# A change to a kernel

A Trainium2 kernel in raw Bass. Each change is traced through the code before it is run; then its result is given, and at the end why.

## The inputs

From the reference program:

~~~python
kernel_name = 'mk_conv_attn_hybrid_d2_conv_nchw384_bd3b13'
~~~

The reference program's inputs, by name, type and shape:

~~~text
x: float32 [8, 384, 32, 32]
L0_conv_norm_w: float32 [384]
L0_conv_in_proj_w: float32 [768, 384]
L0_conv_conv1d_w: float32 [384, 4]
L0_conv_conv1d_b: float32 [384]
L0_conv_x_proj_w: float32 [56, 384]
L0_conv_dt_proj_w: float32 [384, 24]
L0_conv_dt_proj_b: float32 [384]
L0_conv_A_log: float32 [384, 16]
L0_conv_D_param: float32 [384]
L0_conv_out_proj_w: float32 [384, 384]
L0_conv_scale_mod: float32 [1]
L0_conv_dw_w: float32 [384, 3, 3]
L0_conv_dw_b: float32 [384]
L0_conv_res_scale: float32 [1]
L1_attn_Wq: float32 [384, 384]
L1_attn_bq: float32 [384]
L1_attn_Wk: float32 [384, 384]
L1_attn_bk: float32 [384]
L1_attn_Wv: float32 [384, 384]
L1_attn_bv: float32 [384]
L1_attn_Wo: float32 [384, 384]
L1_attn_bo: float32 [384]
L1_ffn_c_fc_1: float32 [1536, 32]
L1_ffn_c_fc_2: float32 [1, 12]
L1_ffn_c_proj_1: float32 [32, 1536]
L1_ffn_c_proj_2: float32 [12, 1]
~~~

## The kernel

This version passes the check below. Parts that the changes do not touch are left out, as marked.

~~~python
from contextlib import ExitStack
import concourse.bass as bass
from concourse import mybir
F32 = mybir.dt.float32
BF16 = mybir.dt.bfloat16
ALU = mybir.AluOpType
ACT = mybir.ActivationFunctionType
AX = mybir.AxisListType.X
NB, C, HH, WW = 8, 384, 32, 32
L = HH * WW
KT = C // 128
HALF = L // 2
NS = 16
NTAP = 4
RANK = 24
NH, DH = 6, 64
QT = L // 128
FF = 1536
NF = FF // 128
KI = 32
WP = WW + 2
UP = L + 2 * (NTAP - 1)
ROWS = 2 * NS * KT
DROWS = NS * KT
VK = KT - 1
VROWS = 2 * NS * VK
(V_NW, V_CB, V_DTB, V_D, V_DWB, V_BQ, V_BK, V_BV, V_BO) = range(9)
V_CW, V_DW, V_A = 9, 13, 22
NV = V_A + NS
GROUPS = []
for _h in range(0, NH, 2):
    for _g in (_h, _h + 1):
        GROUPS += [[(_g, QT - 1, 0)]] + [[(_g, i, 0), (_g, QT - 2 - i, 128 * (i + 1))] for i in range(QT // 2 - 1)]
    GROUPS.append([(_h, QT // 2 - 1, 0), (_h + 1, QT // 2 - 1, HALF)])
NG = len(GROUPS)
NPJ = 20
FGRP = 3
NFG = NF // FGRP
ITEMS = (
    [("step_in", k, 0.5) for k in range(KT)] + [("step_log", 0, 1.0)] + [("step_sum", k, 0.4) for k in range(KT)]
    + [("ln_mean", 0, 0.8), ("ln_var", 0, 0.9), ("ln_scale", 0, 0.9)]
    + [("proj", t, 0.75) for t in range(NPJ)]
    + [x for p in range(NG + 1) for x in (("scores", p, 0.9), ("values", p, 0.9))]
    + [("ctx_t", g, 0.4) for g in range(6)]
    + [("wo", t, 0.75) for t in range(6)]
    + [("ln_mean", 1, 0.8), ("ln_var", 1, 0.9), ("ln_scale", 1, 0.9), ("mlp_in", 0, 1.5)]
    + [x for c in range(2) for x in [("mlp", c * (NFG + 1) + q, 1.6) for q in range(NFG + 1)] + [("mlp_out", c, 0.7)]]
    + [("next_square", 0, 0.8), ("next_mean", 0, 1.0), ("next_norm", 0, 1.0)]
)
def slots():
    total = sum(w for _, _, w in ITEMS)
    out, at = [[] for _ in range(ROWS)], 0.0
    for kind, n, w in ITEMS:
        out[min(ROWS - 1, int(at * ROWS / total))].append((kind, n))
        at += w
    return out
SLOTS = slots()
NEXT = ("next_square", "next_mean", "next_norm")
STEP = ("step_in", "step_log", "step_sum")
ALONE = [(kind, n) for kind, n, _ in ITEMS if kind not in NEXT + STEP]
def beside(r, layer1, more):
    return [(kind, n) for kind, n in SLOTS[r] if kind in STEP or layer1 and (more or kind not in NEXT)]
def hybrid_block(nc, x, chan, scal, k128, k32, w_in, w_x, w_dt, w_out, wq, wk, wv, wo, fc1, fc2, pr1, pr2, kept, out):
    with ExitStack() as ctx:
        def sb(name, shape, dt=F32):
            return ctx.enter_context(nc.sbuf_tensor(name, shape, dt))
        def sem(name):
            return ctx.enter_context(nc.semaphore(name))
        vec = sb("vec", [128, KT, NV])
        consts = sb("consts", [128, 256])
        ident, ones_c = consts[:, 0:128], consts[:, 128:256]
# ... lines 72 to 94 left out
        hb = [sb(f"hb{i}", [128, L]) for i in range(3)]
        b_sb = sb("b_sb", [128, L])
        bc3 = [sb(f"bc3_{d}", [96, L], BF16) for d in range(2)]
        narrow = sb("narrow", [128, L])
        xr = narrow[0:KI, :]
        dtr = [narrow[32:32 + RANK, :], narrow[96:96 + RANK, :]]
        rr = narrow[64:64 + KI, :]
        early = du_f[:, 0, 0:256]
# ... lines 103 to 107 left out
        prob = sb("prob", [128, L])
        pt = sb("pt", [128, L])
        def tiled(area):
            return area[:, 0:KT * L].rearrange("p (k t) -> p k t", k=KT)
# ... lines 112 to 114 left out
        uc_f = tiled(area2)
        xnext, xsq, rstd = tiled(area2), tiled(area1), prob
        gate = du_f
        soft = [[dA[0], dA[1], b_sb], [tiled(area1)[:, k, :] for k in range(KT)]]
        uc = [uc_f, uc_b]
        du = [du_f, uc_b]
        xn1, xn2 = tiled(xn_area), tiled(area1)
        sq_of = [tiled(area0), tiled(area2)]
        lnx_of = [xn1, xn2]
        qT, kT, ctxT = tiled(area0), tiled(area1), tiled(area0)
        vtok = area2[:, :].rearrange("p (j c) -> p j c", j=QT)
        ctxk = xn_area[:, :].rearrange("p (j c) -> p j c", j=QT)
        hid = area0[:, 0:2 * FGRP * HALF].rearrange("p (s f t) -> p s f t", s=2, f=FGRP)
        pB = ctx.enter_context(nc.psum_tensor("pB", [128, L], F32))
        pC = ctx.enter_context(nc.psum_tensor("pC", [128, L], F32))
        pW = ctx.enter_context(nc.psum_tensor("pW", [128, 4, HALF], F32))
        pS = pW[:, 0:2, :].rearrange("p b t -> p (b t)")
        pT = pW[:, 2:4, :].rearrange("p b t -> p (b t)")
        dt_bank = [pB, pC, pS, pT, pS, pT]
        consts_in, prep_act, prep_dve, prep_pe, prep_pool = (
            sem(n) for n in ("consts_in", "prep_act", "prep_dve", "prep_pe", "prep_pool"))
        x_in, xn_in, win_in, out_dma, kept_out, kept_in = (
            sem(n) for n in ("x_in", "xn_in", "win_in", "out_dma", "kept_out", "kept_in"))
        pad_zero, sq_ready, ms_ready, ms_log, rstd_ready, xn_ready, ip_ready, ip_evac = (
            sem(n) for n in ("pad_zero", "sq_ready", "ms_ready", "ms_log", "rstd_ready", "xn_ready", "ip_ready",
                             "ip_evac"))
        dw_step, dwt_ready, dwp_step, sig_ready, loc_ready, xres_ready, cv_step, uc_ready = (
            sem(n) for n in ("dw_step", "dwt_ready", "dwp_step", "sig_ready", "loc_ready", "xres_ready", "cv_step", "uc_ready"))
        xd_ready, xd_evac, split_step, yd_ready = (sem(n) for n in ("xd_ready", "xd_evac", "split_step", "yd_ready"))
        dt_ready, relu_done, sp_abs, sp_exp, sp_ready, delta_ready, du_ready = (
            sem(n) for n in ("dt_ready", "relu_done", "sp_abs", "sp_exp", "sp_ready", "delta_ready", "du_ready"))
# ... lines 146 to 157 left out
        def at(per, b, n):
            v = b * per + n
            return max(v, 0) if isinstance(v, int) else v
        def latest(b):
            return min(b, NB - 1) if isinstance(b, int) else b
        def samples(eng, iteration):
            iteration(0, True, False, True)
            with eng.Fori(1, NB - 1) as b:
                iteration(b, True, True, True)
            iteration(NB - 1, True, True, False)
            iteration(NB, False, True, False)
        def rows():
            return [(r, r // DROWS, r % DROWS // KT, r % KT) for r in range(ROWS)]
        def flow(d, ap):
            return ap if d == 0 else ap[:, ::-1]
        block = ctx.enter_context(nc.Block())
        @block.sync
        def _(sp):
            def load_next(b):
                sp.dma_start(xnext, x[b].rearrange("(k p) t -> p k t", p=128)).then_inc(xn_in, 16)
            sp.dma_start(ip_w, w_in.rearrange("(k p) e -> p k e", p=128)).then_inc(win_in, 16)
            load_next(0)
            for dst, src in ((vec[:, :, :], chan.rearrange("(k p) v -> p k v", p=128)),
# ... lines 181 to 194 left out
                sp.dma_start(dst, src).then_inc(consts_in, 16)
            def iteration(b, layer0, layer1, more):
                if layer0:
                    sp.wait_ge(xa_ready, at(6, b, 0))
# ... lines 199 to 224 left out
        NCONST = 17 * 16
        @block.tensor
        def _(pe):
# ... lines 228 to 236 left out
            def project(bank, w, cols, src, toks, done):
                for k in range(KT):
                    mm = pe.matmul(bank, w[:, k, cols], src[:, k, toks], start=(k == 0), stop=(k == KT - 1))
                mm.then_inc(done, 1)
            def in_project(b, part):
                if part == 0:
                    pe.wait_ge(xn_ready, at(3, b, 3))
                    pe.wait_ge(rstd_ready, at(1, b, 1))
                    pe.wait_ge(win_in, 16 if isinstance(b, int) else at(16, b, 0))
                else:
                    pe.wait_ge(xa_ready, at(6, b, 0))
                for t in range(6 * part, 6 * part + 6):
                    m, c = t // 2, t % 2
                    if t % 6 >= 4:
                        pe.wait_ge(ip_evac, at(12, b, t - 3))
                    elif t >= 6:
                        pe.wait_ge(ip_evac, at(12, b, 6))
                    for k in range(KT):
                        mm = pe.matmul(pW[:, t % 4, :], ip_w[:, k, 128 * m:128 * m + 128],
                                       xnp[:, k, 1 + 16 * c:17 + 16 * c, 1:1 + WW],
                                       start=(k == 0), stop=(k == KT - 1))
                    mm.then_inc(ip_ready, 1)
            def average(bank, src, toks, done):
                for k in range(KT):
                    mm = pe.matmul(bank, ones_c, src[:, k, toks], start=(k == 0), stop=(k == KT - 1))
                mm.then_inc(done, 1)
            def step_size(b, d, k):
                g = KT * d + k
                pe.wait_ge(xd_evac, at(4, b, 2 + 2 * d))
                if g < 2:
                    pe.wait_ge(m2_done, at(ROWS, b, 0))
                    pe.wait_ge(bsb_ready, at(2 * NS, b, 0))
                if g >= 4:
                    pe.wait_ge(relu_done, at(6, b, g - 1))
                    pe.wait_ge(sp_abs, at(6, b, g - 1))
                for c in range(2):
                    mm = pe.matmul(dt_bank[g][:, c * HALF:(c + 1) * HALF], dt_w[d][:, 128 * k:128 * k + 128],
                                   dtr[d][:, c * HALF:(c + 1) * HALF], start=True, stop=True)
                mm.then_inc(dt_ready, 1)
            def spread(b, d, n, bank, row, done):
                for c in range(2):
                    mm = pe.matmul(bank[:, c * HALF:(c + 1) * HALF], sel_bf[0:96, row:row + 1].broadcast_to([96, 128]),
                                   bc3[d][:, c * HALF:(c + 1) * HALF], start=True, stop=True)
                mm.then_inc(done, 1)
            def spread_b(b, d, n):
                if n == 0:
                    pe.wait_ge(split_step, at(10, b, 5 * (d + 1)))
                if d == 0 and n == 0:
                    pe.wait_ge(relu_done, at(6, b, 2))
                    pe.wait_ge(sp_abs, at(6, b, 2))
                else:
                    pe.wait_ge(m1_done, at(VROWS, b, VK * (NS * d + n)))
                spread(b, d, n, pB, n, b_ready)
            def spread_c(b, d, n):
                if d or n:
                    pe.wait_ge(m2_done, at(ROWS, b, DROWS * d + KT * n))
                spread(b, d, n, pC, NS + n, c_ready)
            def item(kind, n, b):
# ... lines 295 to 297 left out
                elif kind == "ln_mean":
                    for c in range(2):
                        if n == 0:
                            pe.wait_ge(xa_ready, at(6, a, 6))
                            pe.wait_ge(relu_done, at(6, latest(b), 6))
                            pe.wait_ge(sp_abs, at(6, latest(b), 6))
                        else:
                            pe.wait_ge(wo_add, at(6, a, 6))
# ... lines 306 to 386 left out
                    def hidden():
                        pe.wait_ge(xr_evac, at(2, a, 2))
                        if g:
                            pe.wait_ge(h_ready, at(2 * NFG, a, g))
                        if q == 0 and c:
                            pe.wait_ge(x2_ready, at(2, a, c))
                        for f in range(FGRP):
                            ft = FGRP * q + f
                            mm = pe.matmul(pW[:, f, :], fc_w[:, 128 * ft:128 * ft + 128], xr[:, toks],
                                           start=True, stop=True)
                        mm.then_inc(fc_ready, 1)
# ... lines 398 to 408 left out
                elif kind == "mlp_out":
# ... lines 410 to 413 left out
                    mm.then_inc(fo_ready, 1)
                elif kind == "next_mean":
                    pe.wait_ge(x2_ready, at(2, b, 0))
                    pe.wait_ge(xd_evac, at(4, b + 1, 0))
                    pe.wait_ge(sq_ready, at(3, b + 1, 3))
                    for c in range(2):
                        average(pW[:, c, :], xsq, slice(c * HALF, (c + 1) * HALF), ms_ready)
            def iteration(b, layer0, layer1, more):
                if layer0:
                    if isinstance(b, int) and b == 0:
                        item("next_mean", 0, -1)
                        in_project(0, 0)
                    in_project(b, 1)
                    pe.wait_ge(ip_evac, at(12, b, 12))
                    for d in range(2):
                        if d == 1:
                            step_size(b, 0, 0)
                            step_size(b, 0, 1)
                        pe.wait_ge(uc_ready, at(6, b, 3 * d + 3))
                        for c in range(2):
                            for k in range(KT):
                                mm = pe.matmul(pW[0:56, 2 * d + c, :], xp_w[:, k, :],
                                               uc[d][:, k, c * HALF:(c + 1) * HALF], start=(k == 0), stop=(k == KT - 1))
                        mm.then_inc(xd_ready, 1)
                if layer0:
                    step_size(b, 0, 2)
                    spread_b(b, 0, 0)
                    for r, d, n, k in rows():
                        for kind, i in beside(r, layer1, more):
                            item(kind, i, b)
                        if k == 1 and r + KT < ROWS:
                            spread_b(b, (r + KT) // DROWS, (n + 1) % NS)
                        if k == 0:
                            spread_c(b, d, n)
                    if more:
                        if not layer1:
                            item("next_mean", 0, b)
                        in_project(b + 1, 0)
# ... lines 452 to 466 left out
        @block.scalar
        def _(act):
            act.wait_ge(consts_in, NCONST)
            act.wait_ge(prep_pool, 3)
            act.activation(vec[:, :, V_A:V_A + NS], vec[:, :, V_A:V_A + NS], ACT.Exp).then_inc(prep_act, 1)
            act.copy(ident_bf[:, :], ident)
            act.copy(causal_bf[:, :], early[:, 0:128])
            act.copy(sel_bf[:, :], early[:, 128:160]).then_inc(prep_act, 1)
            act.wait_ge(prep_dve, 1)
            def soft_abs(b, d, k):
                if d == 0:
                    act.wait_ge(scan_done, at(ROWS, b, 0))
                    act.wait_ge(m1p_done, at(2 * NS, b, 0))
                    act.wait_ge(delta_ready, at(6, b, 0))
                else:
                    act.wait_ge(cv_step, at(24, b, 24))
                act.wait_ge(dt_ready, at(6, b, 3 * d + k + 1))
                act.activation(soft[d][k][:, :], dt_bank[KT * d + k][:, :], ACT.Abs,
                               bias=vec[:, k, V_DTB:V_DTB + 1]).then_inc(sp_abs, 1)
            def soft_exp(b, d, k):
                act.wait_ge(sp_abs, at(6, b, 3 * d + k + 1))
                act.activation(soft[d][k][:, :], soft[d][k][:, :], ACT.Exp, scale=-1.0).then_inc(sp_exp, 1)
            def soft_log(b, d, k):
                act.wait_ge(sp_exp, at(6, b, 3 * d + k + 1))
                act.activation(soft[d][k][:, :], soft[d][k][:, :], ACT.Ln, bias=1.0).then_inc(sp_ready, 1)
            def decay(b, r):
                d, k = r // DROWS, r % KT
                n = r % DROWS // KT
                act.wait_ge(scan_done, at(ROWS, b, r - 1))
                if r % DROWS < KT:
                    act.wait_ge(delta_ready, at(6, b, 3 * d + 3))
                act.activation(dA[r % 2][:, :], delta[d][:, k, :], ACT.Exp,
                               scale=vec[:, k, V_A + n:V_A + n + 1]).then_inc(da_ready, 1)
            def tap(b, j):
                if j == 0:
                    act.wait_ge(xn_ready, at(3, b, 3))
                    act.wait_ge(m1p_done, at(2 * NS, b, 0))
                    act.wait_ge(y_done, at(ROWS, b, 0))
                if j > 2:
                    act.wait_ge(dwp_step, at(8, b, j - 2))
                win = xnp[:, VK, j // 3:j // 3 + HH, j % 3:j % 3 + WW]
                dst = gate[:, VK, :] if j == 0 else hb[j % 2][:, :]
                act.activation(dst.rearrange("p (h w) -> p h w", w=WW), win, ACT.Identity,
                               bias=vec[:, VK, V_DWB:V_DWB + 1] if j == 0 else 0.0,
                               scale=vec[:, VK, V_DW + j:V_DW + j + 1]).then_inc(dwt_ready, 1)
            def copy_u(b):
                for t in range(6):
                    m, c = t // 2, t % 2
                    act.wait_ge(ip_ready, at(12, b, t + 1))
                    act.wait_ge(pad_zero, at(6, b, 6))
                    act.copy(up[:, m, NTAP - 1 + c * HALF:NTAP - 1 + (c + 1) * HALF], pW[:, t % 4, :])\
                        .then_inc(ip_evac, 1)
                    if t >= 3:
                        tap(b, t - 3)
            def copy_b(b, d, n):
                act.wait_ge(b_ready, at(2 * NS, b, NS * d + n + 1))
                act.wait_ge(m1p_done, at(2 * NS, b, NS * d + n))
                if d == 0 and n == 0:
                    act.wait_ge(delta_ready, at(6, b, 3))
                act.copy(b_sb[:, :], pB[:, :]).then_inc(bsb_ready, 1)
            def item(kind, n, b, early):
                a = b - 1
                if kind == "step_in" and not early:
                    soft_abs(b, 1, n)
                    soft_exp(b, 1, n)
                elif kind == "step_log" and early:
                    for k in range(KT):
                        soft_log(b, 1, k)
                elif kind == "ln_var" and early:
                    for c in range(2):
                        if n == 0:
                            act.wait_ge(du_ready, at(6, latest(b), 3))
                        act.wait_ge(ln_xc, at(4, a, 2 * n + c + 1))
                        toks = slice(c * HALF, (c + 1) * HALF)
                        act.activation(sq_of[n][:, :, toks], lnx_of[n][:, :, toks], ACT.Square).then_inc(ln_sq, 1)
                elif kind == "ln_scale" and early:
                    for c in range(2):
                        act.wait_ge(ln_var, at(4, a, 2 * n + c + 1))
                        act.activation(prob[:, c * HALF:(c + 1) * HALF], pW[:, 2 * c + 1, :], ACT.Ln,
                                       bias=eps5).then_inc(ln_log, 1)
                    for c in range(2):
                        act.wait_ge(ln_log, at(4, a, 2 * n + c + 1))
                        act.activation(prob[:, c * HALF:(c + 1) * HALF], prob[:, c * HALF:(c + 1) * HALF], ACT.Exp,
                                       scale=-0.5).then_inc(ln_rs, 1)
                elif kind == "proj" and not early:
                    act.wait_ge(pj_ready, at(NPJ, a, n + 1))
                    act.wait_ge(ln_var, at(4, a, 2))
                    bank = pW[:, n % 4, :]
                    if n < 12:
                        m, c = n % 6 // 2, n % 2
                        toks = slice(c * HALF, (c + 1) * HALF)
                        if n >= 6:
                            act.wait_ge(delta_ready, at(6, latest(b), 6))
                        if n < 6:
                            ev = act.activation(qT[:, m, toks], bank, ACT.Identity, bias=bq_s[:, m:m + 1], scale=0.125)
# ... lines 562 to 566 left out
                elif kind == "values" and early:
                    if n:
                        g = n - 1
                        for half in range(2):
                            act.wait_ge(tr_ready, at(2 * NG, a, 2 * g + half + 1))
                            if g:
                                act.wait_ge(pv_done, at(NG, a, g))
                            act.copy(pt[:, half * HALF:(half + 1) * HALF], pW[:, 2 + half, :]).then_inc(pt_ready, 1)
                    if n < NG:
                        act.wait_ge(nmax_ready, at(NG, a, n + 1))
# ... lines 577 to 588 left out
                elif kind == "ctx_t" and not early:
                    m, c = n // 2, n % 2
                    act.wait_ge(ct_ready, at(6, a, n + 1))
                    act.activation(ctxT[:, m, c * HALF:(c + 1) * HALF], pW[:, n % 4, :], ACT.Identity,
                                   bias=vec[:, m, V_BV:V_BV + 1]).then_inc(ct_evac, 1)
                elif kind == "mlp_in" and not early:
                    for c in range(2):
                        act.wait_ge(xr_ready, at(2, a, c + 1))
                        act.copy(xr[:, c * HALF:(c + 1) * HALF], pW[0:KI, c, :]).then_inc(xr_evac, 1)
                elif kind == "mlp" and not early:
                    c, q = n // (NFG + 1), n % (NFG + 1)
# ... lines 600 to 605 left out
                    else:
                        act.wait_ge(r_done, at(2 * NFG, a, g))
                        act.copy(rr[:, c * HALF:(c + 1) * HALF], pW[0:KI, 3, :]).then_inc(r_evac, 1)
                elif kind == "next_square" and early:
                    act.wait_ge(xn_in, at(16, b + 1, 16))
                    act.wait_ge(xr_ready, at(2, b, 0))
                    act.wait_ge(cv_step, at(24, b + 1, 0))
                    for k in range(KT):
                        act.activation(xsq[:, k, :], xnext[:, k, :], ACT.Square).then_inc(sq_ready, 1)
                elif kind == "next_mean" and not early:
                    act.wait_ge(ms_ready, at(2, b + 1, 2))
                    act.wait_ge(tr_ready, at(2 * NG, b, 0))
                    act.activation(rstd[:, :], pS, ACT.Ln, bias=eps6).then_inc(ms_log, 1)
                    act.wait_ge(ms_log, at(1, b + 1, 1))
                    act.activation(rstd[:, :], rstd[:, :], ACT.Exp, scale=-0.5).then_inc(rstd_ready, 1)
            def iteration(b, layer0, layer1, more):
                if layer0:
                    if isinstance(b, int) and b == 0:
                        item("next_square", 0, -1, True)
                        item("next_mean", 0, -1, False)
                        copy_u(0)
                    for t in range(6, 12):
                        m, c = t // 2 - 3, t % 2
                        act.wait_ge(ip_ready, at(12, b, t + 1))
                        act.wait_ge(yz_ready, at(3, b, 0))
                        act.activation(zs[:, m, c * HALF:(c + 1) * HALF], pW[:, t % 4, :], ACT.Silu).then_inc(ip_evac, 1)
                        tap(b, t - 3)
                    for k in range(KT):
                        if k < VK:
                            act.wait_ge(dw_step, at(9 * VK, b, 8 * VK + k + 1))
                        else:
                            act.wait_ge(dwp_step, at(8, b, 8))
                        act.activation(gate[:, k, :], gate[:, k, :], ACT.Sigmoid).then_inc(sig_ready, 1)
                    for d in range(2):
                        for k in range(KT):
                            act.wait_ge(cv_step, at(24, b, 12 * d + 9 + k + 1))
                            act.activation(uc[d][:, k, :], uc[d][:, k, :], ACT.Silu,
                                           bias=vec[:, k, V_CB:V_CB + 1]).then_inc(uc_ready, 1)
                        act.wait_ge(xd_ready, at(2, b, d + 1))
                        act.wait_ge(dwp_step, at(8, b, 8))
                        act.copy(hb[d][0:32, :], pW[0:32, 2 * d:2 * d + 2, :].rearrange("p b t -> p (b t)"))\
                            .then_inc(xd_evac, 1)
                        act.copy(dtr[d], pW[32:56, 2 * d:2 * d + 2, :].rearrange("p b t -> p (b t)"))\
                            .then_inc(xd_evac, 1)
                        if d == 0:
                            soft_abs(b, 0, 0)
                            soft_abs(b, 0, 1)
                    soft_abs(b, 0, 2)
                    for k in range(KT):
                        soft_exp(b, 0, k)
                    for k in range(KT):
                        soft_log(b, 0, k)
                    copy_b(b, 0, 0)
                    decay(b, 0)
                    for r, d, n, k in rows():
                        for kind, i in beside(r, layer1, more):
                            item(kind, i, b, True)
# ... lines 663 to 668 left out
                    if more:
                        if not layer1:
                            item("next_square", 0, b, True)
                            item("next_mean", 0, b, False)
# ... lines 673 to 679 left out
        def _(dve):
# ... lines 681 to 695 left out
            def relu(b, d, k):
                dve.wait_ge(sp_abs, at(6, b, 3 * d + k + 1))
                if d == 0:
                    dve.wait_ge(da_ready, at(ROWS, b, 0))
                else:
                    dve.wait_ge(kept_out, at(16, b, 16))
                dve.tensor_scalar(delta[d][:, k, :], dt_bank[KT * d + k][:, :], vec[:, k, V_DTB:V_DTB + 1], 0.0,
                                  ALU.add, ALU.max).then_inc(relu_done, 1)
            def soft_sum(b, d, k):
                dve.wait_ge(relu_done, at(6, b, 3 * d + k + 1))
                dve.wait_ge(sp_ready, at(6, b, 3 * d + k + 1))
                dve.tensor_tensor(delta[d][:, k, :], delta[d][:, k, :], soft[d][k][:, :], ALU.add)\
                   .then_inc(delta_ready, 1)
            def times_u(b, d, k):
                dve.wait_ge(delta_ready, at(6, b, 3 * d + k + 1))
                if d == 0:
                    dve.wait_ge(m1_done, at(VROWS, b, 0))
                    dve.wait_ge(m1p_done, at(2 * NS, b, 0))
                    dve.wait_ge(xres_ready, at(3, b, 3))
                else:
                    dve.wait_ge(yd_ready, at(6, b, 6))
                dve.tensor_tensor(du[d][:, k, :], delta[d][:, k, :], uc[d][:, k, :], ALU.mult).then_inc(du_ready, 1)
            def depthwise(b, lo, hi):
                for step in range(lo, hi):
# ... lines 720 to 723 left out
                    if j == 0:
                        dve.wait_ge(xn_ready, at(3, b, k + 1))
                        dve.tensor_scalar(acc, win, w, vec[:, k, V_DWB:V_DWB + 1], ALU.mult, ALU.add)\
                           .then_inc(dw_step, 1)
# ... lines 728 to 731 left out
            def finish(b, t):
                m, c = t // 2, t % 2
                toks = slice(c * HALF, (c + 1) * HALF)
                dve.wait_ge(op_ready, at(6, b, t + 1))
                dve.wait_ge(kept_in, at(16, b, 16))
                dve.wait_ge(out_dma, at(16, b, 0))
                dve.scalar_tensor_tensor(out=xa[:, m, toks], in0=pW[:, t % 4, :], scalar=g_col,
                                         in1=xres[:, m, toks], op0=ALU.mult, op1=ALU.add).then_inc(xa_ready, 1)
            def causal(b, lo, hi):
                for step in range(lo, hi):
                    d, j, k = step // 12, step % 12 // KT, step % KT
                    off = j if d == 0 else 2 * (NTAP - 1) - j
                    src, w = up[:, k, off:off + L], vec[:, k, V_CW + j:V_CW + j + 1]
                    if j == 0:
                        dve.wait_ge(ip_evac, at(12, b, 2 * k + 2))
                        dve.wait_ge(xn_ready, at(3, b, 3))
                        dve.wait_ge(m1_done, at(VROWS, b, 0))
                        dve.wait_ge(m1p_done, at(2 * NS, b, 0))
                        dve.tensor_scalar(uc[d][:, k, :], src, w, None, ALU.mult).then_inc(cv_step, 1)
                    else:
                        dve.wait_ge(cv_step, at(24, b, step - 2))
                        dve.scalar_tensor_tensor(out=uc[d][:, k, :], in0=src, scalar=w, in1=uc[d][:, k, :],
                                                 op0=ALU.mult, op1=ALU.add).then_inc(cv_step, 1)
            def split(b, d):
                low = hb[2][0:32, 0:HALF].bitcast(BF16)
                rest, parts = hb[d][0:32, :], bc3[d]
                dve.wait_ge(xd_evac, at(4, b, 2 * d + 1))
                dve.wait_ge(c_ready, at(2 * NS, b, 0))
                dve.tensor_copy(parts[0:32, :], rest).then_inc(split_step, 1)
                dve.wait_ge(split_step, at(10, b, 5 * d + 1))
                dve.tensor_tensor(rest, rest, parts[0:32, :], ALU.subtract).then_inc(split_step, 1)
                dve.wait_ge(split_step, at(10, b, 5 * d + 2))
                dve.tensor_copy(low, rest).then_inc(split_step, 1)
                dve.wait_ge(split_step, at(10, b, 5 * d + 3))
                dve.tensor_tensor(parts[64:96, :], rest, low, ALU.subtract).then_inc(split_step, 1)
                dve.tensor_copy(parts[32:64, :], low).then_inc(split_step, 1)
            def skip(b, d):
                for k in range(KT):
                    dve.wait_ge(uc_ready, at(6, b, 3 * d + k + 1))
                    dcol = vec[:, k, V_D:V_D + 1]
                    if d == 0:
                        dve.wait_ge(op_ready, at(6, b, 0))
                        dve.tensor_scalar(y[:, k, :], uc[0][:, k, :], dcol, None, ALU.mult).then_inc(yd_ready, 1)
                    else:
                        dve.wait_ge(yd_ready, at(6, b, k + 1))
                        dve.scalar_tensor_tensor(out=y[:, k, :], in0=uc[1][:, k, :], scalar=dcol,
                                                 in1=y[:, k, :], op0=ALU.mult, op1=ALU.add).then_inc(yd_ready, 1)
            def input_row(b, r, n, k, d):
                if k == 0:
                    dve.wait_ge(bsb_ready, at(2 * NS, b, NS * d + n + 1))
                dve.wait_ge(y_done, at(ROWS, b, r - 2))
                if n == 0:
                    dve.wait_ge(du_ready, at(6, b, 3 * d + k + 1))
                    dve.wait_ge(split_step, at(10, b, 10))
                dve.tensor_tensor(hb[r % 3][:, :], du[d][:, k, :], pB[:, :], ALU.mult).then_inc(m1_done, 1)
            def scan_row(b, r, n, k, d):
                dve.wait_ge(da_ready, at(ROWS, b, r + 1))
                if k < VK:
                    dve.wait_ge(m1_done, at(VROWS, b, VK * (NS * d + n) + k + 1))
                else:
                    dve.wait_ge(m1p_done, at(2 * NS, b, NS * d + n + 1))
                buf = hb[r % 3]
                dve.tensor_tensor_scan(flow(d, buf[:, :]), flow(d, dA[r % 2][:, :]), flow(d, buf[:, :]), 0.0,
                                       ALU.mult, ALU.add).then_inc(scan_done, 1)
            def output_row(b, r, n, k, d):
                if k == 0:
                    dve.wait_ge(c_ready, at(2 * NS, b, NS * d + n + 1))
                dve.wait_ge(scan_done, at(ROWS, b, r + 1))
                dve.tensor_tensor(hb[r % 3][:, :], hb[r % 3][:, :], pC[:, :], ALU.mult).then_inc(m2_done, 1)
            def item(kind, n, b, early):
                a = b - 1
                if kind == "step_in" and not early:
                    relu(b, 1, n)
                elif kind == "step_sum" and not early:
                    soft_sum(b, 1, n)
                    times_u(b, 1, n)
                elif kind == "ln_mean" and not early:
                    for c in range(2):
                        toks = slice(c * HALF, (c + 1) * HALF)
                        if n == 0:
                            dve.wait_ge(ip_ready, at(12, latest(b), 12))
                        dve.wait_ge(ln_mean, at(4, a, 2 * n + c + 1))
                        dve.tensor_tensor(lnx_of[n][:, :, toks], xa[:, :, toks],
                                          pW[:, 2 * c:2 * c + 1, :].broadcast_to([128, KT, HALF]),
                                          ALU.subtract).then_inc(ln_xc, 1)
                elif kind == "values" and early and n < NG:
                    dve.wait_ge(s_ready, at(NG, a, n + 1))
                    if n >= 2:
# ... lines 820 to 847 left out
                elif kind == "next_norm" and early:
# ... lines 849 to 855 left out
                    for k in range(KT):
                        dve.scalar_tensor_tensor(out=xnp[:, k, 1:1 + HH, 1:1 + WW],
                                                 in0=xnext[:, k, :].rearrange("p (h w) -> p h w", w=WW),
                                                 scalar=vec[:, k, V_NW:V_NW + 1],
                                                 in1=rstd[:, :].rearrange("p (h w) -> p h w", w=WW),
                                                 op0=ALU.mult, op1=ALU.mult).then_inc(xn_ready, 1)
            def iteration(b, layer0, layer1, more):
                if layer0:
                    if isinstance(b, int) and b == 0:
                        item("next_norm", 0, -1, True)
                    depthwise(b, 0, 12)
                    for t in range(6):
                        if not (isinstance(b, int) and b == 0):
                            finish(b - 1, t)
                        if t < 3:
                            depthwise(b, 12 + 2 * t, 14 + 2 * t)
                        else:
                            causal(b, t - 3, t - 2)
                    causal(b, 3, 24)
                    for k in range(KT):
                        dve.wait_ge(sig_ready, at(3, b, k + 1))
                        acc = gate[:, k, :].rearrange("p (h w) -> p h w", w=WW)
                        dve.scalar_tensor_tensor(out=acc, in0=acc, scalar=rs_col, in1=xnp[:, k, 1:1 + HH, 1:1 + WW],
                                                 op0=ALU.mult, op1=ALU.mult).then_inc(loc_ready, 1)
                    split(b, 0)
                    for k in range(KT):
                        relu(b, 0, k)
                    skip(b, 0)
                    skip(b, 1)
                    split(b, 1)
                    for k in range(KT):
                        soft_sum(b, 0, k)
                    for k in range(KT):
                        times_u(b, 0, k)
                    before = None
                    for r, d, n, k in rows():
                        for kind, i in beside(r, layer1, more):
                            item(kind, i, b, True)
                        if k < VK:
# ... lines 895 to 917 left out
        def _(pool):
            pool.memset(small[0:1, 32:33], 1.0).then_inc(prep_pool, 1)
            pool.memset(narrow[:, :], 0.0).then_inc(prep_pool, 1)
            pool.memset(stat[:, :, :], 0.0).then_inc(prep_pool, 1)
            def item(kind, n, b):
                a = b - 1
                if kind == "ln_scale":
                    for c in range(2):
                        toks = slice(c * HALF, (c + 1) * HALF)
                        pool.wait_ge(ln_rs, at(4, a, 2 * n + c + 1))
                        pool.tensor_tensor(lnx_of[n][:, :, toks], lnx_of[n][:, :, toks],
                                           prob[:, c * HALF:(c + 1) * HALF].unsqueeze(1).broadcast_to([128, KT, HALF]),
                                           ALU.mult).then_inc(ln_xn, 1)
            def iteration(b, layer0, layer1, more):
                if layer0:
                    for j in range(1, 9):
                        pool.wait_ge(dwt_ready, at(9, b, j + 1))
                        pool.wait_ge(dwp_step, at(8, b, j - 1))
                        pool.tensor_tensor(gate[:, VK, :], gate[:, VK, :], hb[j % 2][:, :], ALU.add)\
                            .then_inc(dwp_step, 1)
                    for k in range(KT):
                        pool.wait_ge(loc_ready, at(3, b, k + 1))
                        pool.wait_ge(x_in, at(16, b, 16))
                        pool.tensor_tensor(xres[:, k, :], xres[:, k, :], gate[:, k, :], ALU.add).then_inc(xres_ready, 1)
                    for r, d, n, k in rows():
                        for kind, i in beside(r, layer1, more):
                            item(kind, i, b)
                        if k == 0:
                            last = r + VK
                            if d or n:
                                pool.wait_ge(y_done, at(ROWS, b, r))
                                if n == 0:
                                    pool.wait_ge(du_ready, at(6, b, 6))
                            else:
                                pool.wait_ge(du_ready, at(6, b, KT))
                                pool.wait_ge(split_step, at(10, b, 10))
                                pool.wait_ge(y_done, at(ROWS, b, r))
                            pool.wait_ge(bsb_ready, at(2 * NS, b, NS * d + n + 1))
                            pool.tensor_tensor(hb[last % 3][:, :], du[d][:, VK, :], b_sb[:, :], ALU.mult)\
                                .then_inc(m1p_done, 1)
                        pool.wait_ge(m2_done, at(ROWS, b, r + 1))
                        if r < KT:
                            pool.wait_ge(yd_ready, at(6, b, 6))
                        else:
                            pool.wait_ge(y_done, at(ROWS, b, r - 2))
                        pool.tensor_tensor(y[:, k, :], y[:, k, :], hb[r % 3][:, :], ALU.add).then_inc(y_done, 1)
                else:
                    for kind, i in ALONE:
                        item(kind, i, b)
            samples(pool, iteration)
def constants():
    import numpy as np
# ... lines 970 to 973 left out
    c[0:96, 384:416] = np.tile(np.eye(32), (3, 1))
# ... lines 975 to 981 left out
def kernel(**inputs):
# ... lines 983 to 986 left out
    at = {n[8:]: np.asarray(v) for n, v in inputs.items() if n.startswith("L1_attn_")}
# ... lines 988 to 1008 left out
    for name, a in arrays.items():
        a = np.ascontiguousarray(a)
        feed[f"in_{name}"] = a
        args.append(nc.dram_tensor(f"in_{name}", a.shape, mybir.dt.from_np(a.dtype), kind="ExternalInput").ap())
    out = nc.dram_tensor("out_x", (NB, C, L), F32, kind="ExternalOutput").ap()
    kept = nc.dram_tensor("kept_residual", (C, L), F32, kind="Internal").ap()
# ... lines 1015 to 1018 left out
~~~

## The check

Each version is built for the chip and then run in the instruction-level simulator with its race detector on. The run must end, and the outputs must be finite and agree with the reference within bounds. A version can fail by a data race, a semaphore race, a deadlock, NaN or inf, wrong values, a read of memory that it has not written, or a refusal by the build. The simulator fills memory that was never written with NaN and refuses most reads of bytes that still belong to an earlier tile. The race detector takes semaphore waits and drains, with what follows from them, as order. Queue order serves between TensorE's matmuls and transposes, except in the row-tile case below; on another engine it does not order a compute instruction's write after an earlier compute instruction's read, whatever the distance. It also counts as data races, when nothing orders them, two engines on one PSUM bank and 32-partition quadrant, reads included; two matmuls from different row tiles of one tiling mode into one bank and quadrant; and two Pool instructions in which different Q7 cores both read or both write the same 16 partitions, the cores being counted from each operand's start partition. A wait on an engine's compute instruction covers its earlier compute instructions. Most reads of SBUF or PSUM bytes last written under another tensor's name are refused, padding included.

## Change 1, to the kernel above

~~~diff
--- before.py
+++ after.py
@@ -37,7 +37,7 @@
 FGRP = 3
 NFG = NF // FGRP
 ITEMS = (
-    [("step_in", k, 0.5) for k in range(KT)] + [("step_log", 0, 1.0)] + [("step_sum", k, 0.4) for k in range(KT)]
+    [("step_bc", 0, 0.5)] + [("step_in", k, 0.5) for k in range(KT)] + [("step_log", 0, 1.0)] + [("step_sum", k, 0.4) for k in range(KT)]
     + [("ln_mean", 0, 0.8), ("ln_var", 0, 0.9), ("ln_scale", 0, 0.9)]
     + [("proj", t, 0.75) for t in range(NPJ)]
     + [x for p in range(NG + 1) for x in (("scores", p, 0.9), ("values", p, 0.9))]
@@ -56,7 +56,7 @@
     return out
 SLOTS = slots()
 NEXT = ("next_square", "next_mean", "next_norm")
-STEP = ("step_in", "step_log", "step_sum")
+STEP = ("step_bc", "step_in", "step_log", "step_sum")
 ALONE = [(kind, n) for kind, n, _ in ITEMS if kind not in NEXT + STEP]
 def beside(r, layer1, more):
     return [(kind, n) for kind, n in SLOTS[r] if kind in STEP or layer1 and (more or kind not in NEXT)]
@@ -128,6 +128,7 @@
         pB = ctx.enter_context(nc.psum_tensor("pB", [128, L], F32))
         pC = ctx.enter_context(nc.psum_tensor("pC", [128, L], F32))
         pW = ctx.enter_context(nc.psum_tensor("pW", [128, 4, HALF], F32))
+        bc_raw = [pt[64 * d:64 * d + 32, :] for d in range(2)]
         pS = pW[:, 0:2, :].rearrange("p b t -> p (b t)")
         pT = pW[:, 2:4, :].rearrange("p b t -> p (b t)")
         dt_bank = [pB, pC, pS, pT, pS, pT]
@@ -262,7 +263,7 @@
                 mm.then_inc(done, 1)
             def step_size(b, d, k):
                 g = KT * d + k
-                pe.wait_ge(xd_evac, at(4, b, 2 + 2 * d))
+                pe.wait_ge(xd_evac, at(4, b, (1, 1, 2, 4, 4, 4)[g]))
                 if g < 2:
                     pe.wait_ge(m2_done, at(ROWS, b, 0))
                     pe.wait_ge(bsb_ready, at(2 * NS, b, 0))
@@ -426,17 +427,15 @@
                     in_project(b, 1)
                     pe.wait_ge(ip_evac, at(12, b, 12))
                     for d in range(2):
-                        if d == 1:
-                            step_size(b, 0, 0)
-                            step_size(b, 0, 1)
                         pe.wait_ge(uc_ready, at(6, b, 3 * d + 3))
                         for c in range(2):
                             for k in range(KT):
                                 mm = pe.matmul(pW[0:56, 2 * d + c, :], xp_w[:, k, :],
                                                uc[d][:, k, c * HALF:(c + 1) * HALF], start=(k == 0), stop=(k == KT - 1))
                         mm.then_inc(xd_ready, 1)
-                if layer0:
-                    step_size(b, 0, 2)
+                        if d == 0:
+                            for k in range(KT):
+                                step_size(b, 0, k)
                     spread_b(b, 0, 0)
                     for r, d, n, k in rows():
                         for kind, i in beside(r, layer1, more):
@@ -473,6 +472,10 @@
             act.copy(causal_bf[:, :], early[:, 0:128])
             act.copy(sel_bf[:, :], early[:, 128:160]).then_inc(prep_act, 1)
             act.wait_ge(prep_dve, 1)
+            def narrow_copies(b, d):
+                act.wait_ge(xd_ready, at(2, b, d + 1))
+                act.copy(dtr[d], pW[32:56, 2 * d:2 * d + 2, :].rearrange("p b t -> p (b t)")).then_inc(xd_evac, 1)
+                act.copy(bc_raw[d], pW[0:32, 2 * d:2 * d + 2, :].rearrange("p b t -> p (b t)")).then_inc(xd_evac, 1)
             def soft_abs(b, d, k):
                 if d == 0:
                     act.wait_ge(scan_done, at(ROWS, b, 0))
@@ -526,10 +529,12 @@
                 act.copy(b_sb[:, :], pB[:, :]).then_inc(bsb_ready, 1)
             def item(kind, n, b, early):
                 a = b - 1
-                if kind == "step_in" and not early:
+                if kind == "step_bc" and early:
+                    narrow_copies(b, 1)
+                elif kind == "step_in" and not early:
                     soft_abs(b, 1, n)
                     soft_exp(b, 1, n)
-                elif kind == "step_log" and early:
+                elif kind == "step_log" and not early:
                     for k in range(KT):
                         soft_log(b, 1, k)
                 elif kind == "ln_var" and early:
@@ -540,6 +545,8 @@
                         toks = slice(c * HALF, (c + 1) * HALF)
                         act.activation(sq_of[n][:, :, toks], lnx_of[n][:, :, toks], ACT.Square).then_inc(ln_sq, 1)
                 elif kind == "ln_scale" and early:
+                    if n == 0:
+                        act.wait_ge(split_step, at(10, latest(b), 10))
                     for c in range(2):
                         act.wait_ge(ln_var, at(4, a, 2 * n + c + 1))
                         act.activation(prob[:, c * HALF:(c + 1) * HALF], pW[:, 2 * c + 1, :], ACT.Ln,
@@ -630,27 +637,20 @@
                         act.wait_ge(yz_ready, at(3, b, 0))
                         act.activation(zs[:, m, c * HALF:(c + 1) * HALF], pW[:, t % 4, :], ACT.Silu).then_inc(ip_evac, 1)
                         tap(b, t - 3)
+                    for d in range(2):
+                        for k in range(KT):
+                            act.wait_ge(cv_step, at(24, b, 12 * d + 9 + k + 1))
+                            act.activation(uc[d][:, k, :], uc[d][:, k, :], ACT.Silu,
+                                           bias=vec[:, k, V_CB:V_CB + 1]).then_inc(uc_ready, 1)
+                    narrow_copies(b, 0)
                     for k in range(KT):
                         if k < VK:
                             act.wait_ge(dw_step, at(9 * VK, b, 8 * VK + k + 1))
                         else:
                             act.wait_ge(dwp_step, at(8, b, 8))
                         act.activation(gate[:, k, :], gate[:, k, :], ACT.Sigmoid).then_inc(sig_ready, 1)
-                    for d in range(2):
-                        for k in range(KT):
-                            act.wait_ge(cv_step, at(24, b, 12 * d + 9 + k + 1))
-                            act.activation(uc[d][:, k, :], uc[d][:, k, :], ACT.Silu,
-                                           bias=vec[:, k, V_CB:V_CB + 1]).then_inc(uc_ready, 1)
-                        act.wait_ge(xd_ready, at(2, b, d + 1))
-                        act.wait_ge(dwp_step, at(8, b, 8))
-                        act.copy(hb[d][0:32, :], pW[0:32, 2 * d:2 * d + 2, :].rearrange("p b t -> p (b t)"))\
-                            .then_inc(xd_evac, 1)
-                        act.copy(dtr[d], pW[32:56, 2 * d:2 * d + 2, :].rearrange("p b t -> p (b t)"))\
-                            .then_inc(xd_evac, 1)
-                        if d == 0:
-                            soft_abs(b, 0, 0)
-                            soft_abs(b, 0, 1)
-                    soft_abs(b, 0, 2)
+                    for k in range(KT):
+                        soft_abs(b, 0, k)
                     for k in range(KT):
                         soft_exp(b, 0, k)
                     for k in range(KT):
@@ -753,9 +753,10 @@
                         dve.scalar_tensor_tensor(out=uc[d][:, k, :], in0=src, scalar=w, in1=uc[d][:, k, :],
                                                  op0=ALU.mult, op1=ALU.add).then_inc(cv_step, 1)
             def split(b, d):
-                low = hb[2][0:32, 0:HALF].bitcast(BF16)
-                rest, parts = hb[d][0:32, :], bc3[d]
-                dve.wait_ge(xd_evac, at(4, b, 2 * d + 1))
+                low = prob[64 * d:64 * d + 32, 0:HALF].bitcast(BF16)
+                rest, parts = bc_raw[d], bc3[d]
+                dve.wait_ge(xd_evac, at(4, b, 2 * d + 2))
+                dve.wait_ge(xn_ready, at(3, b, 3))
                 dve.wait_ge(c_ready, at(2 * NS, b, 0))
                 dve.tensor_copy(parts[0:32, :], rest).then_inc(split_step, 1)
                 dve.wait_ge(split_step, at(10, b, 5 * d + 1))
@@ -782,7 +783,6 @@
                 dve.wait_ge(y_done, at(ROWS, b, r - 2))
                 if n == 0:
                     dve.wait_ge(du_ready, at(6, b, 3 * d + k + 1))
-                    dve.wait_ge(split_step, at(10, b, 10))
                 dve.tensor_tensor(hb[r % 3][:, :], du[d][:, k, :], pB[:, :], ALU.mult).then_inc(m1_done, 1)
             def scan_row(b, r, n, k, d):
                 dve.wait_ge(da_ready, at(ROWS, b, r + 1))
@@ -800,7 +800,9 @@
                 dve.tensor_tensor(hb[r % 3][:, :], hb[r % 3][:, :], pC[:, :], ALU.mult).then_inc(m2_done, 1)
             def item(kind, n, b, early):
                 a = b - 1
-                if kind == "step_in" and not early:
+                if kind == "step_bc" and not early:
+                    split(b, 1)
+                elif kind == "step_in" and not early:
                     relu(b, 1, n)
                 elif kind == "step_sum" and not early:
                     soft_sum(b, 1, n)
@@ -872,17 +874,16 @@
                         else:
                             causal(b, t - 3, t - 2)
                     causal(b, 3, 24)
+                    skip(b, 0)
+                    skip(b, 1)
+                    split(b, 0)
                     for k in range(KT):
                         dve.wait_ge(sig_ready, at(3, b, k + 1))
                         acc = gate[:, k, :].rearrange("p (h w) -> p h w", w=WW)
                         dve.scalar_tensor_tensor(out=acc, in0=acc, scalar=rs_col, in1=xnp[:, k, 1:1 + HH, 1:1 + WW],
                                                  op0=ALU.mult, op1=ALU.mult).then_inc(loc_ready, 1)
-                    split(b, 0)
                     for k in range(KT):
                         relu(b, 0, k)
-                    skip(b, 0)
-                    skip(b, 1)
-                    split(b, 1)
                     for k in range(KT):
                         soft_sum(b, 0, k)
                     for k in range(KT):
@@ -950,7 +951,6 @@
                                     pool.wait_ge(du_ready, at(6, b, 6))
                             else:
                                 pool.wait_ge(du_ready, at(6, b, KT))
-                                pool.wait_ge(split_step, at(10, b, 10))
                                 pool.wait_ge(y_done, at(ROWS, b, r))
                             pool.wait_ge(bsb_ready, at(2 * NS, b, NS * d + n + 1))
                             pool.tensor_tensor(hb[last % 3][:, :], du[d][:, VK, :], b_sb[:, :], ALU.mult)\
~~~

### Trace

1. The diff, hunk by hunk.
 - `ITEMS`, `STEP`: new item `("step_bc", 0, 0.5)` at the head.
 - `bc_raw`: views `pt[0:32]` and `pt[64:96]`.
 - `step_size`: threshold on `xd_evac` becomes `(1, 1, 2, 4, 4, 4)[g]`.
 - PE iteration: all d=0 `step_size` calls now stand between the two `xp_w` products.
 - ACT: `narrow_copies` copies `dtr[d]` first, then `bc_raw[d]`; d=1 runs in `step_bc`; `step_log` turns late; `ln_scale` gains a `split_step` wait; all six Silu copies and `narrow_copies(b, 0)` go before the Sigmoids.
 - DVE: `split` uses `prob` for `low` and `pt` for `rest`, waits one more on `xd_evac`, and gains `xn_ready`; `skip` and `split(b, 0)` move up; `split(b, 1)` goes to `step_bc`.
 - DVE `input_row` and Pool lose a `split_step` wait.

2. Does `step_size` read `dtr` early, or overwrite undrained banks? For b=0, ACT now counts `dtr[0]` as 1, `bc_raw[0]` as 2, `dtr[1]` as 3, `bc_raw[1]` as 4. For g=0 and 1 the wait is 1, which covers `dtr[0]`; the targets are `pB` and `pC`. For g=2 the target is `pS`, which is pW banks 0 and 1, where the d=0 product lies; the wait of 2 covers both copies. For g=3 the target is `pT`, holding the d=1 product, and the wait is 4. For g=4 (`pS`) `relu_done` and `sp_abs` at 3 cover the d=0 readers. For b=7 the same offsets sit on 28. The thresholds agree with the copies.

3. Does the new PE order deadlock? PE issues product d=0 after `uc_ready` 3, then g=0 needs `xd_evac` 1. ACT performs six Silus, needing `cv_step` 24 from DVE `causal(b, 3, 24)`, which waits on nothing after it. Then ACT takes `xd_ready` 1 and copies. DVE `skip` needs `uc_ready` 6, and `split(b, 0)` needs `xd_evac` 2, both before the Sigmoids on ACT. The Sigmoids need `dw_step` and `dwp_step` from earlier work; DVE's gating products need those Sigmoids; `relu` needs `sp_abs`, whose `soft_abs` follows them. `spread_b(b, 0, 0)` needs `split_step` 5, `relu_done` 2 and `sp_abs` 2, all reachable. No cycle appears here.

4. In the rows, `step_bc` has weight 0.5 at offset 0, so it falls in slot 0 of 96. ACT early copies need `xd_ready` 2, which PE reaches before its rows. DVE late `split(b, 1)` needs `xd_evac` 4. PE's d=1 `spread_b` needs `split_step` 10, and first comes at r = 46 (k=1, r+3 = 49, d=1). That is far after slot 0.

5. Could `pt` be overwritten while in use? The attention of the previous iteration reads `pt` on PE before this iteration's `xp_w` products. ACT's copies wait on `xd_ready`, and a wait on an engine's compute instruction covers its earlier compute instructions. For the other direction, attention's ACT copies into `pt` come in `values`, after `ln_scale`, which now waits `at(10, latest(b), 10)`. For b=8 that is 80, the total after sample 7. This orders the DVE reads of `bc_raw[1]` before the new writes. Some `pt` users lie in left-out item lines.

6. Could `prob` clash? `rstd = prob` is read by `next_norm`, counted on `xn_ready`; `split` waits on 3(b+1), so DVE's own reads are finished. ACT's next writes to `prob` are in `ln_scale`, after `split_step` 10. The two `low` areas, partitions 0-31 and 64-95, hold 1024 bf16 in 512 fp32 columns, written before being read.

7. Are the removed `split_step` waits needed? They protected `hb[0]`, `hb[1]` and `hb[2]`, which held `rest` and `low`. `split` no longer touches `hb`, and PE reads of `bc3` have their own `split_step` wait. The dropped `dwp_step` wait before `xd_evac` likewise guarded `hb[d]`; it survives at the third Sigmoid. These removals are justified.

8. Are the new operands legal? ACT writes `pt[64:96]` from PSUM partitions 0-31: single input, starts at quadrant boundaries. Now `split` for d=0: `dve.tensor_tensor(rest, rest, parts[0:32, :], ALU.subtract)` has `rest = pt[0:32]` and `parts = bc3[0][0:32]`; both inputs start at partition 0. The later subtraction takes `rest` and `low`, both at 0. These are fine.

9. For d=1 the same line is not the same. `rest = bc_raw[1] = pt[64:96]` starts at partition 64, while `parts[0:32, :]` is `bc3[1][0:32]`, a `[96, L]` tensor, starting at partition 0. The second input comes from SBUF too. Before the change `rest` was `hb[1][0:32]`, also at 0, so the pair matched. `low` moves to `prob[64:96]` with `rest`, so only this subtraction is split across quadrants 2 and 0.

10. Is that allowed? The Trainium skill's page "VectorE: DVE Perf Modes" says the compiler back end compares the start partitions of the SBUF inputs of `tensor_tensor` and refuses the instruction with NCC_IBIR297 when they differ. The same page describes a possible hang for two such inputs when a later vector instruction is exposed. Here the next DVE line waits on `split_step` `5 * d + 2`, incremented by this very instruction, which would close the hang. The refusal does not depend on waits. Partition starts are static, so no schedule avoids it.

11. Remaining places. `skip` moving before `split` keeps its `op_ready` and `yd_ready` waits. Late `step_log` still precedes DVE's `step_sum` through `sp_ready`. SBUF growth is nil, since only views are added.

12. Weighing: waits, counts and buffer lifetimes hold on the printed lines. One fault is certain on every schedule and met before any run: the d=1 subtraction in `split` takes SBUF inputs starting at partitions 64 and 0. The forecast is that the build refuses the kernel.

Verdict before the run: the build refuses it (chance of passing: 6 in 100).

### Result

The version passed the check.

## Why change 1 passed

A near version deadlocked:

~~~text
DeadlockException: Deadlock detected!
simulate(): machine quiescent with 41 timeline(s) still parked — deadlock:
  core 0 I-12143: parked on SemWait { wait: SyncWait { sync_type: semaphore, id: 145, ant_name: Some("m2_done"), wait_mode: sem_ge_imm, wait_value: Some(2), wait_reg: None }, receive_overhead_ns: 8 }
  core 0 I-270: parked on SemWait { wait: SyncWait { sync_type: semaphore, id: 145, ant_name: Some("m2_done"), wait_mode: sem_ge_imm, wait_value: Some(3), wait_reg: None }, receive_overhead_ns: 29 }
  core 0
~~~

From that version to this one:

~~~diff
--- before.py
+++ after.py
@@ -535,5 +535,5 @@
                     soft_abs(b, 1, n)
                     soft_exp(b, 1, n)
-                elif kind == "step_log" and early:
+                elif kind == "step_log" and not early:
                     for k in range(KT):
                         soft_log(b, 1, k)
~~~

The place most easily broken is the row that holds both `step_in` 2 and `step_log`. The weights in `ITEMS` sum to 103.4 with `step_bc` included, so `int(at * ROWS / total)` puts `step_in` 0 and 1 in row 0. `step_in` 2 starts at 1.5 (1.39) and `step_log` at 2.0 (1.86), so both fall in row 1.

On ACT, `step_in` runs in the late pass. `soft_log(b, 1, 2)` waits for `sp_exp` at 6b+6, which only `soft_exp(b, 1, 2)` raises, on the same queue. The line `elif kind == "step_log" and not early:` keeps the log after that increment, since `beside` preserves item order.

In the near version the log is early in row 1, ahead of `step_in` 2 of that row, so ACT waits on its own later instruction. The message names `m2_done` waits of 2 and 3. They match Pool's `at(ROWS, b, r + 1)` at row 1 and PE's `spread_c` at n=1, likely starved because the stuck ACT issues neither a further decay nor the `soft_abs(b, 1, 2)` whose `sp_abs` DVE's `relu` in row 1 waits for. The parked ACT wait is not in the printed part.

Before the change the total was 102.9 and all three `step_in` items fell in row 0 (the third at 0.93), with the log in row 1 (1.40), so an early log was safe. The deciding rule is the code's: a queue cannot pass its own unmet wait.

The trace in hindsight. Step 10 went wrong. The fact in step 9 is right: `dve.tensor_tensor(rest, rest, parts[0:32, :], ALU.subtract)` has inputs at partitions 64 and 0 for d=1. But step 10 took the compiler back end's NCC_IBIR297, stated by the Trainium skill, as a certain refusal in this check. The run was not refused, so this check's build did not apply that refusal, and the verdict in step 12 fell with it. The simulator pass says nothing about the chip. The hang condition there needs a later exposed instruction, and `dve.wait_ge(split_step, at(10, b, 5 * d + 2))` follows at once, as step 10 itself noted.

Step 4 computed the row of `step_bc` only and never recomputed the rows of the items it shifted. Step 11 checked `step_log` only against `step_sum` through `sp_ready`, not against `sp_exp` raised on ACT itself. Recounting the weights would have shown `step_in` 2 and `step_log` sharing row 1. Step 6 is also too broad: in sample 0 `layer1` is false, so ACT's next write to `prob` is `rstd` in `next_mean`, not `ln_scale`. It is still ordered, because it waits on `ms_ready` from PE, whose d=1 `spread_b` had waited on `split_step` 10.

To carry over. When an item is inserted into a weighted schedule, recompute which row every later item falls in, and check that a waiter does not come before its own producer on the same queue within a row.
